# A change to a kernel

A Trainium2 kernel in raw Bass. Each change is traced through the code before it is run; then its result is given, and at the end why.

## The inputs

The reference program's inputs, by name, type and shape:

~~~text
x: float32 [6250, 256]
src: int32 [106250]
dst: int32 [106250]
edge_attr_128: float32 [106250, 128]
edge_weight1: float32 [106250, 1]
node_vec1: float32 [6250, 1]
node_vec1_n2: float32 [6250, 1]
L0_gnn_W1: float32 [256, 512]
L0_gnn_b1: float32 [512]
L0_gnn_g1: float32 [512]
L0_gnn_bt1: float32 [512]
L0_gnn_W2: float32 [512, 256]
L0_gnn_b2: float32 [256]
L0_gnn_g2: float32 [256]
L0_gnn_bt2: float32 [256]
L0_gnn_eps_gin: float32 []
L1_gnn_Wq: float32 [256, 256]
L1_gnn_bq: float32 [256]
L1_gnn_Wk: float32 [256, 256]
L1_gnn_bk: float32 [256]
L1_gnn_Wv: float32 [256, 256]
L1_gnn_bv: float32 [256]
L1_gnn_Wo: float32 [256, 256]
L1_gnn_bo: float32 [256]
L2_gnn_z_in: float32 [512, 256]
L2_gnn_z_out: float32 [512, 256]
L2_gnn_W_cent: float32 [1, 256]
L2_gnn_b_cent: float32 [256]
L2_gnn_W_vor: float32 [1, 256]
L2_gnn_b_vor: float32 [256]
L2_gnn_W_sum: float32 [128, 256]
L2_gnn_b_sum: float32 [256]
L3_gnn_W_in: float32 [256, 256]
L3_gnn_b_in: float32 [256]
L3_gnn_W_out: float32 [256, 256]
L3_gnn_b_out: float32 [256]
L3_gnn_W_ih: float32 [768, 512]
L3_gnn_b_ih: float32 [768]
L3_gnn_W_hh: float32 [768, 256]
L3_gnn_b_hh: float32 [768]
~~~

## The kernel

This version passes the check below. Parts that the changes do not touch are left out, as marked.

~~~python
import numpy as np
import concourse.bass as bass
from concourse import mybir
from contextlib import ExitStack
F32 = mybir.dt.float32
BF16 = mybir.dt.bfloat16
I32 = mybir.dt.int32
ALU = mybir.AluOpType
ACT = mybir.ActivationFunctionType
AX = mybir.AxisListType
P = 128
N, D, E, EA = 6250, 256, 106250, 128
HID = 2 * D
HEADS, HD = 8, 32
SCALE = 1.0 / float(np.sqrt(HD))
EPS = 1e-5
NW = -(-N // P)
NPAD = NW * P
TAIL = N - (NW - 1) * P
NC = -(-E // P) + 1
U = 16
IT = -(-(NC - 1 + NW - 1) // U)
STEPS = IT * U
# ... lines 24 to 27 left out
AW = D + HEADS
GROUPS = P // HEADS
# ... lines 30 to 39 left out
EW = EA + 1
# ... lines 41 to 46 left out
class Kit:
    pass
def sbuf(nc, ctx, name, shape, dt=F32):
    return ctx.enter_context(nc.sbuf_tensor(name, shape, dt))
class Arena:
    def __init__(self, region):
        self.region, self.at = region, 0
    def take(self, shape, dt=F32):
        words = int(np.prod(shape[1:])) * (2 if dt == BF16 else 4)
        words = -(-words // 4)
        part = self.region[0:shape[0], self.at:self.at + words]
        self.at += words
        assert self.at <= self.region.shape[1], (self.at, self.region.shape)
        if dt != F32:
            part = part.bitcast(dt)
        if len(shape) == 3:
            part = part.rearrange("p (a b) -> p a b", a=shape[1])
        if len(shape) == 4:
            part = part.rearrange("p (a b c) -> p a b c", a=shape[1], b=shape[2])
        return part
def psum(nc, ctx, name, shape, dt=F32):
    return ctx.enter_context(nc.psum_tensor(name, shape, dt))
def sems(nc, k, *names):
    new = [nc.alloc_semaphore(n) for n in names]
    k.stage_sems += new
    return new
# ... lines 73 to 86 left out
        room = Arena(k.big[:, :])
# ... lines 88 to 116 left out
        block = ctx.enter_context(nc.Block())
        @block.sync
        def _(sp):
            sp.dma_start(last_i[:, :], dst_rows[:, P - 1:P].rearrange("c o -> o c"),
                         allow_slow_non_contiguous=True).then_inc(s_last, 16)
            sp.dma_start(k.X, x_rows.rearrange("(w p) d -> p w d", p=P)).then_inc(s_x, 16)
            sp.dma_start(k.src_p, k.src_rows).then_inc(s_x, 16)
            sp.wait_ge(s_rel, 3 * RT)
            sp.dma_start(k.key_row[P:].rearrange("(t p e) -> p t e", p=P, e=P), key_f[:, :, :]).then_inc(s_rows, 16)
            sp.dma_start(k.key_row[P - 1:P].rearrange("(a b) -> a b", a=1), low_key[:, :]).then_inc(s_rows, 16)
            sp.wait_ge(s_rows, 32)
            sp.wait_ge(s_x, 32)
# ... lines 129 to 213 left out
def bin_positions(nc, k, ctx, room):
# ... lines 215 to 220 left out
    room = k.binning
# ... lines 222 to 228 left out
    total = room.take([NW, 1])
# ... lines 230 to 234 left out
    s_fill, s_filled, s_key, s_hot, s_counted, s_line, s_start, s_wins, s_spread, s_taken, s_row = sems(
        nc, k, *(f"bp_{n}" for n in ("fill", "filled", "key", "hot", "counted", "line", "start", "wins", "spread",
                                     "taken", "row")))
# ... lines 238 to 246 left out
    def tensor(pe):
        pe.wait_ge(s_key, 2)
        def count_bins(g):
            pe.wait_ge(s_hot, g + 1)
            for j in range(OCT):
                c = g * OCT + j
                ins = pe.matmul(counts[0:NW, c * 2 // NC, c % (NC // 2):c % (NC // 2) + 1], hot[:, g % 2, j, :],
# ... lines 254 to 263 left out
        def rank(g):
# ... lines 265 to 269 left out
            for j in range(OCT):
                c = g * OCT + j
                ins = pe.matmul(out[:, j * NW:(j + 1) * NW], base[:, c:c + 1].to_broadcast([NW, P]),
# ... lines 273 to 284 left out
    def vector(dve):
# ... lines 286 to 313 left out
        lines = {
# ... lines 315 to 332 left out
            20: lambda: (dve.wait_ge(s_wins, 2),
                         dve.tensor_scalar(k.bin_base.rearrange("p (h c) -> p h c", h=2), counts[:, :, 0:ROWS // 2], float(P),
                                           None, ALU.mult).then_inc(s_line, 1),
# ... lines 336 to 348 left out
    def finish(dve):
        dve.wait_ge(s_taken, 2 * OCTS)
        at = k.place
        part = bin_i
        dve.tensor_copy(at, places).then_inc(s_row, 1)
        dve.wait_ge(s_row, 3)
        dve.tensor_scalar(part, at, P - 1, 3, ALU.bitwise_and, ALU.logical_shift_left).then_inc(s_row, 1)
        dve.tensor_scalar(k.src_p, at, 7, OCT - 1, ALU.logical_shift_right, ALU.bitwise_and).then_inc(s_row, 1)
        dve.wait_ge(s_row, 5)
        dve.tensor_tensor(part, part, k.src_p, ALU.bitwise_or).then_inc(s_row, 1)
        dve.tensor_scalar(at, at, 10, 10, ALU.logical_shift_right, ALU.logical_shift_left).then_inc(s_row, 1)
        dve.wait_ge(s_row, 7)
        dve.tensor_tensor(at, at, part, ALU.bitwise_or).then_inc(s_row, 1)
    work.sync, work.tensor, work.vector, work.finish = sync, tensor, vector, finish
    return work
def first_gather(nc, k, table):
    width = D + 1
    with ExitStack() as ctx:
        room = Arena(k.side)
        ring = room.take([P, U, D + 1])
        onehot = room.take([P, HALF, P])
        sums = [psum(nc, ctx, f"l0_sums{i}", [P, 512]) for i in range(4)]
        s_zero, s_hot, s_sum, s_acc = sems(nc, k, *(f"l0_{n}" for n in ("zero", "hot", "sum", "acc")))
        s_row, row0 = k.s_row, k.rows_before
        k.rows_before += 16 * IT
        work = bin_positions(nc, k, ctx, room)
        block = ctx.enter_context(nc.Block())
        @block.gpsimd
        def _(pool):
            for s in range(STEPS):
                u = s % U
                if u % QUAD == 0 and s >= U:
                    pool.wait_ge(s_sum, s + QUAD - U)
                pool.indirect_dma_start(ring[:, u, 0:D], None, table, bass.IndirectOffsetOnAxis(
                    ap=k.idx[:, s:s + 1], axis=0)).then_inc(s_row[u], 16)
        @block.sync
        def _(sp):
            work.sync(sp, s_sum)
# ... lines 387 to 400 left out
        def _(dve):
# ... lines 402 to 405 left out
            def add(s, win):
# ... lines 407 to 409 left out
                here = k.acc[:, bass.ds(win * AW, width)]
                dve.tensor_tensor(here, sums[s % 4][:, 0:width], here, ALU.add).then_inc(s_acc, 1)
            dve.memset(ring[:, :, D:D + 1], 1.0).then_inc(s_zero, 1)
            hot(0)
            dve.memset(k.acc[:, :], 0.0)
# ... lines 415 to 419 left out
                    hot(s + QUAD)
                add(s, win[s % U])
                beside(s)
            work.finish(dve)
def node_window(w):
    return bass.ds(w * D, D)
def sum_window(w, width=D):
    return bass.ds(w * AW, width)
def over_windows(engine, *stages, slots=2):
    lead = -(-(slots + max(lag for _, lag in stages)) // PLACES) * PLACES
    def place(n):
        for function, lag in stages:
            if 0 <= n - lag < NW:
                function(n - lag, (n - lag) % slots, TAIL if n - lag == NW - 1 else P)
    for n in range(lead):
        place(n)
    for turn in range(0, (NW - 1 - lead) // PLACES):
        for part in range(PLACES):
            for function, lag in stages:
                function(turn * PLACES + (lead + part - lag), (part - lag) % slots, P)
    for n in range(NW - 1, NW + max(lag for _, lag in stages)):
        place(n)
def early(w, n):
    return isinstance(w, int) and w < n
def row_moments(dve, k, x, stats, chain, base):
    dve.bn_stats(stats[:, 0:6], x).then_inc(chain, 1)
# ... lines 446 to 541 stand in the diff
                sp.dma_start(nodes_in[:, 1, :], a["node_vec1"]).then_inc(s_w, 16)
                def send(w, slot, nodes):
                    sp.wait_ge(s_both, w + 1)
                    sp.dma_start(k.node_gates[bass.ds(w * P, P), :], both[:, slot, :]).then_inc(s_sent[slot], 16)
                over_windows(sp, (send, 0))
                sp.wait_ge(s_sent[0], 16 * (NW + 1) // 2)
                sp.wait_ge(s_sent[1], 16 * (NW // 2))
            @block.gpsimd
            def _(pool):
                def add_gates(w, slot, nodes):
                    pool.wait_ge(s_gate, w + 1)
                    if not early(w, 2):
                        pool.wait_ge(s_sent[slot], (w - slot) * 8)
                    pool.tensor_tensor(both[:, slot, :], gates[:, slot * 2, :], gates[:, slot * 2 + 1, :],
                                       ALU.add).then_inc(s_both, 1)
                over_windows(pool, (add_gates, 0))
# ... lines 558 to 571 stand in the diff
                        dve.wait_ge(s_both, w - 1)
                    for n in range(2):
# ... lines 574 to 581 stand in the diff
                dve.wait_ge(s_root, 1)
                dve.reciprocal(scale1[:, :], root1[:, :]).then_inc(s_norm1, 1)
                dve.tensor_tensor(mean1[:, :], moments[:, :, 0], cols[:, 0, :], ALU.add).then_inc(s_norm1, 1)
                dve.wait_ge(s_norm1, 6)
                dve.tensor_tensor(scale1[:, :], scale1[:, :], cols[:, 1, :], ALU.mult).then_inc(s_norm1, 1)
                dve.tensor_tensor(shift1[:, :], cols[:, 0, :], mean1[:, :], ALU.subtract).then_inc(s_norm1, 1)
                dve.wait_ge(s_norm1, 8)
                dve.tensor_tensor(shift1[:, :], shift1[:, :], scale1[:, :], ALU.mult).then_inc(s_norm1, 1)
                dve.wait_ge(s_norm1, 9)
# ... lines 591 to 610 stand in the diff
                def column_sums(w, slot, nodes):
                    pool.wait_ge(s_usq, w + 1)
                    pool.wait_ge(s_tot, w * 2 + 2)
                    pool.sem_inc(s_tick, 1)
                    pool.tensor_tensor(total[0:nodes, 0:D], total[0:nodes, 0:D], k.acc[0:nodes, sum_window(w)],
                                       ALU.add).then_inc(s_tot, 1)
                    pool.tensor_tensor(total[0:nodes, D:2 * D], total[0:nodes, D:2 * D], squares[0:nodes, slot, :],
                                       ALU.add).then_inc(s_tot, 1)
# ... lines 619 to 633 stand in the diff
                dve.wait_ge(s_row, 1)
                dve.tensor_tensor(scale, mean, mean, ALU.mult).then_inc(s_row, 1)
                dve.wait_ge(s_row, 2)
                dve.scalar_tensor_tensor(out=var, in0=tot_ps[:, D:2 * D], scalar=1.0 / N, in1=scale, op0=ALU.mult,
                                         op1=ALU.subtract).then_inc(s_row, 1)
                dve.wait_ge(s_row, 3)
                dve.tensor_scalar(var, var, 0.0, None, ALU.max).then_inc(s_row, 1)
                dve.wait_ge(s_root, 2)
                dve.reciprocal(var, shift).then_inc(s_row, 1)
                dve.wait_ge(s_row, 5)
                dve.tensor_tensor(scale, var, g2[:, :], ALU.mult).then_inc(s_row, 1)
                dve.wait_ge(s_row, 6)
                dve.tensor_tensor(mean, mean, scale, ALU.mult).then_inc(s_row, 1)
                dve.wait_ge(s_row, 7)
                dve.tensor_tensor(shift, bt2[:, :], mean, ALU.subtract).then_inc(s_row, 1)
                dve.wait_ge(s_bc, 1)
# ... lines 650 to 684 stand in the diff
                pe.matmul(bc_ps[:, :], k.ones[0:1, :], row[:, 2:4, :].rearrange("o a d -> o (a d)"),
                          start=True, stop=True).then_inc(s_bc, 1)
def gin_close_and_project(nc, k, a):
    with ExitStack() as ctx:
        room = Arena(k.sims[:, 2 * D:])
        wq = room.take([P, 2, D])
        wkv = room.take([P, 2, 2 * D])
        bias = room.take([P, 3 * D])
        new = room.take([P, 2, D])
        turned = room.take([P, 2, D])
        kv = room.take([P, 2, 2 * D])
        part = room.take([P, 2, D])
        stats = room.take([P, 2 * 9])
        zps = [psum(nc, ctx, f"qkv_z{i}", [P, 512]) for i in range(2)]
        qps = [psum(nc, ctx, f"qkv_q{i}", [P, 512]) for i in range(2)]
        kps = [psum(nc, ctx, f"qkv_k{i}", [P, 512]) for i in range(2)]
        x = k.X.rearrange("p w d -> p (w d)")
        s_w, s_part, s_res, s_mom, s_root, s_inv, s_new, s_kept, s_zps, s_zt, s_qkv, s_kv, s_tick = sems(
            nc, k, *(f"qkv_{n}" for n in ("w", "part", "res", "mom", "root", "inv", "new", "kept", "zps", "zt", "qkv",
                                          "kv", "tick")))
        s_out = sems(nc, k, "qkv_out0", "qkv_out1")
        block = ctx.enter_context(nc.Block())
        @block.sync
        def _(sp):
            sp.dma_start(wq[:, :, :], a["wq_t"].rearrange("(c p) m -> p c m", p=P)).then_inc(s_w, 16)
            sp.dma_start(wkv[:, :, 0:D], a["wk_t"].rearrange("(c p) m -> p c m", p=P)).then_inc(s_w, 16)
            sp.dma_start(wkv[:, :, D:], a["wv_t"].rearrange("(c p) m -> p c m", p=P)).then_inc(s_w, 16)
            for n, name in enumerate(("L1_gnn_bq", "L1_gnn_bk", "L1_gnn_bv")):
                sp.dma_start(bias[:, n * D:(n + 1) * D], a[name].to_broadcast([P, D])).then_inc(s_w, 16)
            def send(w, slot, nodes):
                sp.wait_ge(s_kv, w + 1)
                sp.dma_start(k.kv_rows[bass.ds(w * P, P), :], kv[:, slot, :]).then_inc(s_out[slot], 16)
            over_windows(sp, (send, 0))
# ... lines 718 to 720 left out
        def _(dve):
            dve.sem_inc(s_new, 2)
            dve.wait_ge(s_w, 16 * 6)
            def residual(w, slot, nodes):
                here = part[:, slot, :]
                dve.wait_ge(s_part, w * 2 + 2)
                dve.scalar_tensor_tensor(out=here, in0=here, scalar=0.0, in1=x[:, node_window(w)], op0=ALU.max,
                                         op1=ALU.add).then_inc(s_res, 1)
            def measure(w, slot, nodes):
                dve.wait_ge(s_res, w * 2 + 1)
                row_moments(dve, k, part[:, slot, :], stats[:, slot * 9:slot * 9 + 9], s_res, w * 2 + 1).then_inc(s_mom, 1)
            def scale(w, slot, nodes):
                st = stats[:, slot * 9:slot * 9 + 9]
                dve.wait_ge(s_root, w + 1)
                dve.reciprocal(st[:, 8:9], st[:, 8:9]).then_inc(s_inv, 1)
                dve.wait_ge(s_inv, w + 1)
                dve.wait_ge(s_zps, w + 1)
                dve.wait_ge(s_kept, w + 1)
                dve.tensor_scalar(new[:, slot, :], part[:, slot, :], st[:, 6:7], st[:, 8:9], ALU.subtract,
                                  ALU.mult).then_inc(s_new, 1)
            def bias_q(w, slot, nodes):
                dve.wait_ge(s_qkv, w + 3)
                dve.tensor_tensor(k.side[:, node_window(w)], qps[slot][:, 0:D], bias[:, 0:D], ALU.add)
            def bias_kv(w, slot, nodes):
                if not early(w, 2):
                    dve.wait_ge(s_out[slot], (w - slot) * 8)
                dve.tensor_tensor(kv[:, slot, :], kps[slot][:, :], bias[:, D:], ALU.add).then_inc(s_kv, 1)
            over_windows(dve, (scale, 2), (residual, 1), (bias_q, 5), (measure, 1), (bias_kv, 5))
        @block.gpsimd
        def _(pool):
            def norm(w, slot, nodes):
                here = part[:, slot, :]
                pool.wait_ge(s_new, w + 1)
                pool.sem_inc(s_tick, 1)
                pool.tensor_tensor(here, k.acc[:, sum_window(w)], k.norm2[:, 0:D], ALU.mult).then_inc(s_part, 1)
                pool.wait_ge(s_part, w * 2 + 1)
                pool.tensor_tensor(here, here, k.norm2[:, D:2 * D], ALU.add).then_inc(s_part, 1)
            over_windows(pool, (norm, 0))
        @block.tensor
        def _(pe):
            pe.sem_inc(s_zps, 2)
            pe.sem_inc(s_qkv, 2)
            pe.wait_ge(s_w, 16 * 6)
            def turn(w, slot, nodes):
                pe.wait_ge(s_new, w + 3)
                pe.wait_ge(s_zt, w + 1)
                for c in range(2):
                    ins = pe.transpose(zps[slot][:, c * P:(c + 1) * P], new[:, slot, c * P:(c + 1) * P], k.ident[:, :])
                ins.then_inc(s_zps, 1)
            def project(w, slot, nodes):
                pe.wait_ge(s_zt, w + 3)
# ... lines 772 to 778 left out
                for c in range(2):
                    ins = pe.matmul(kps[slot][:, :], turned[:, slot, c * P:(c + 1) * P], wkv[:, c, :], start=(c == 0),
                                    stop=(c == 1))
                ins.then_inc(s_qkv, 1)
            over_windows(pe, (turn, 3), (project, 4))
        @block.scalar
        def _(act):
            act.sem_inc(s_zt, 2)
            act.sem_inc(s_kept, 2)
            def keep(w, slot, nodes):
                act.wait_ge(s_new, w + 3)
                act.copy(x[:, node_window(w)], new[:, slot, :]).then_inc(s_kept, 1)
                act.wait_ge(s_zps, w + 3)
                act.wait_ge(s_qkv, w + 1)
                act.copy(turned[:, slot, :], zps[slot][:, 0:D]).then_inc(s_zt, 1)
            def root(w, slot, nodes):
                act.wait_ge(s_mom, w + 1)
                st = stats[:, slot * 9:slot * 9 + 9]
                act.activation(st[:, 8:9], st[:, 7:8], ACT.Sqrt, bias=k.eps[:, 0:1]).then_inc(s_root, 1)
            over_windows(act, (keep, 3), (root, 1))
def edge_scores(nc, k):
    with ExitStack() as ctx:
        room = Arena(k.acc)
# ... lines 802 to 807 left out
        tps = [psum(nc, ctx, f"es_t{i}", [P, 512]) for i in range(4)]
# ... lines 809 to 811 left out
        s_row, row0 = k.s_row, k.rows_before
        k.rows_before += 16 * IT
        block = ctx.enter_context(nc.Block())
        @block.gpsimd
        def _(pool):
            for s in range(STEPS):
                u = s % U
                if u % QUAD == 0:
                    pool.wait_ge(s_prod, s + QUAD)
                    pool.wait_ge(s_stored, s + QUAD)
                pool.indirect_dma_start(ring[:, u, :], None, k.kv_rows, bass.IndirectOffsetOnAxis(
                    ap=k.idx[:, s:s + 1], axis=0)).then_inc(s_row[u], 16)
# ... lines 824 to 839 left out
        def _(pe):
            def turn(it, u):
                pe.wait_ge(s_mark, it * U + (u + 1))
                pe.wait_ge(s_hot, it * U + (u + 1))
                pe.transpose(tps[u % 4][:, 0:P], by_edge[:, u % HALF, :], k.ident[:, :]).then_inc(s_turn, 1)
# ... lines 845 to 857 left out
        def _(act):
            act.sem_inc(s_hot, 4)
            for it in range(0, IT):
                for u in range(U):
                    act.wait_ge(s_turn, it * U + (HALF + u + 1))
                    act.wait_ge(s_q, it * U + (u + 1))
                    act.copy(onehot[:, u % 4, :], tps[u % 4][:, 0:P]).then_inc(s_hot, 1)
        @block.vector
        def _(dve):
# ... lines 867 to 875 left out
            def heads(it, u):
                dve.wait_ge(s_prod, it * U + (U + u + 1))
                at = (it * U + u) * HEADS
# ... lines 879 to 900 left out
        pool.indirect_dma_start(k.bin_rows, bass.IndirectOffsetOnAxis(ap=k.place[:, c:c + 1], axis=0),
                                k.staging[:, g % 2, j, :], None).then_inc(k.s_spread[g % 2], 16)
def softmax_weights(nc, k):
    T = 5
    STEPS_OF_SCAN = 9
    with ExitStack() as ctx:
        room = Arena(k.big[:, 0:NW * AW + NW * D - 2 * OCT * ER])
# ... lines 908 to 911 left out
        stage = room.take([P, T, P])
# ... lines 913 to 918 left out
        tps = [psum(nc, ctx, f"sm_t{i}", [P, P]) for i in range(T)]
        rps = psum(nc, ctx, "sm_r", [1, 2, P])
        cps = psum(nc, ctx, "sm_c", [P, 2])
        s_key, s_mask, s_stage, s_turn, s_in, s_c, s_edge, s_row, s_col, s_back, s_bturn, s_out = sems(
            nc, k, *(f"sm_{n}" for n in ("key", "mask", "stage", "turn", "in", "c", "edge", "row", "col", "back",
                                         "bturn", "out")))
        sims = k.sims.rearrange("p (g j h) -> p j g h", g=GROUPS, h=HEADS)
# ... lines 926 to 929 left out
        block = ctx.enter_context(nc.Block())
        @block.gpsimd
        def _(pool):
            for g in range(EARLY_OCTS):
                spread_oct(pool, k, g)
        @block.sync
        def _(sp):
            sp.dma_start(one, keys(0)).then_inc(s_key, 16)
            sp.dma_start(two, keys(-1)).then_inc(s_key, 16)
            for g in range(EARLY_OCTS // 2):
                load_oct(sp, k, g)
            sp.wait_ge(s_c, STEPS_OF_SCAN)
            sp.dma_start(three, keys(0)).then_inc(s_key, 16)
            sp.dma_start(two, keys(1)).then_inc(s_key, 16)
            for g in range(EARLY_OCTS // 2, EARLY_OCTS + 2):
                load_oct(sp, k, g)
# ... lines 946 to 962 left out
        def _(pe):
            pe.sem_inc(s_turn, T)
            def turn(base):
                for it in range(0, GS // T):
                    for u in range(T):
                        pe.wait_ge(s_stage, it * T + (base + T + u + 1))
                        pe.wait_ge(s_in if base == 0 else s_out, it * T + (u + 1))
                        pe.transpose(tps[u][:, :], stage[:, u, :], k.ident[:, :]).then_inc(s_turn, 1)
# ... lines 971 to 981 left out
        def _(dve):
# ... lines 983 to 1041 left out
            for it in range(0, GS // T):
                for u in range(T):
                    here = sims[:, bass.ds(it * T + u, 1), :, :].rearrange("p j g h -> p (j g) h")
# ... lines 1045 to 1047 left out
def weighted_sums(nc, k):
    with ExitStack() as ctx:
        room = Arena(k.side[:, 0:NW * D - 2 * OCT * ER])
# ... lines 1051 to 1057 left out
        block = ctx.enter_context(nc.Block())
        @block.sync
        def _(sp):
            for s in range(0, STEPS, 2):
                u = s % U
                if s >= U:
                    sp.wait_ge(s_weight, s + 2 - U)
                sp.dma_start(ring[:, u:u + 2, :], k.v_edge[s * P:(s + 2) * P, :].rearrange(
                    "(s p) d -> p s d", p=P)).then_inc(s_v[u // 2], 16)
        @block.scalar
        def _(act):
            for s in range(STEPS):
                if s >= 4:
                    act.wait_ge(s_sum, s - 3)
                act.copy(weighted[:, s % 4, D:], k.sims[:, s * HEADS:(s + 1) * HEADS]).then_inc(s_side, 1)
                g = EARLY_OCTS + 2 + s // 10
                if s % 10 == 9 and g < OCTS:
                    load_oct(act, k, g)
        @block.gpsimd
        def _(pool):
            for g in range(EARLY_OCTS, OCTS):
                spread_oct(pool, k, g)
            for n in range(2):
                pool.wait_ge(k.s_spread[n], 16 * OCT * OCTS // 2)
        @block.tensor
        def _(pe):
            for s in range(STEPS):
                pe.wait_ge(s_weight, s + 1)
                pe.wait_ge(s_side, s + 1)
                pe.wait_ge(s_hot, s + 1)
                if s >= 4:
                    pe.wait_ge(s_acc, s - 3)
                pe.matmul(sums[s % 4][:, 0:AW], onehot[:, s % HALF, :], weighted[:, s % 4, :],
                          start=True, stop=True).then_inc(s_sum, 1)
        @block.vector
        def _(dve):
# ... lines 1094 to 1107 left out
            def add(s, win):
# ... lines 1109 to 1111 left out
                here = k.acc[:, sum_window(win, AW)]
# ... lines 1113 to 1126 left out
def attr_sums(nc, k):
    RING = 3
    with ExitStack() as ctx:
        room = Arena(k.sims)
# ... lines 1131 to 1137 left out
        acc = k.attr_acc.rearrange("p w d -> p (w d)")
        block = ctx.enter_context(nc.Block())
        @block.sync
        def _(sp):
            for q in range(BIN_OCTS):
                if q >= RING:
                    sp.wait_ge(s_sum, (q - RING + 1) * OCT)
                    sp.wait_ge(s_src, 2 * (q - RING + 1))
                sp.dma_start(ring[:, q % RING, :, 0:ER], k.bin_rows[q * OCT * P:(q + 1) * OCT * P, :].rearrange(
                    "(p r) d -> p r d", p=P)).then_inc(s_in[q % RING], 16)
# ... lines 1148 to 1160 left out
        def _(dve):
# ... lines 1162 to 1173 left out
            def add(s, win):
# ... lines 1175 to 1177 left out
                here = acc[:, bass.ds(win * EW, EW)]
# ... lines 1179 to 1192 left out
def attend_close(nc, k, a):
    S = 4
    with ExitStack() as ctx:
        room = Arena(k.sims)
# ... lines 1197 to 1204 left out
        stats = room.take([P, S * 2 * 9])
# ... lines 1206 to 1212 left out
        part = sets.take([P, S, D])
        tps = [psum(nc, ctx, f"ac_t{i}", [P, 512]) for i in range(2)]
# ... lines 1215 to 1222 left out
        s_count, s_index, s_diag, s_bturn, s_bturned, s_proj, s_term, s_tick, s_fetched = sems(
# ... lines 1224 to 1226 left out
        block = ctx.enter_context(nc.Block())
        over = lambda engine, *stages: over_windows(engine, *stages, slots=S)
        turns = lambda w, slot, per: (w - slot) * (16 * per // S)
        moments = lambda slot, n: stats[:, (slot * 2 + n) * 9:(slot * 2 + n) * 9 + 9]
# ... lines 1231 to 1246 left out
        def _(pool):
# ... lines 1248 to 1255 left out
            def add_fetched(w, slot, nodes):
                here = z[:, slot * 2, :]
# ... lines 1258 to 1265 left out
        def _(pe):
            pe.wait_ge(s_w, 16 * 4)
            def turn(w, slot, nodes):
                pe.wait_ge(s_agg, w + 1)
                if not early(w, 2):
                    pe.wait_ge(s_turned, w - 1)
                for c in range(2):
                    ins = pe.transpose(tps[slot % 2][:, c * P:(c + 1) * P], agg[:, slot, c * P:(c + 1) * P], k.ident[:, :])
                ins.then_inc(s_turn, 1)
# ... lines 1275 to 1297 left out
        def _(act):
            def copy_turned(w, slot, nodes):
                act.wait_ge(s_turn, w + 1)
                if not early(w, S):
                    act.wait_ge(s_out, w - (S - 1))
                act.copy(agg_t[:, slot, :], tps[slot % 2][:, 0:D]).then_inc(s_turned, 1)
                act.wait_ge(s_bturn, w + 1)
                if not early(w, S):
                    act.wait_ge(s_proj, w - (S - 1))
                act.copy(sum_t[:, slot, :], sps[slot % 2][:, 0:P]).then_inc(s_bturned, 1)
            def first_root(w, slot, nodes):
                act.wait_ge(s_mom1, w + 1)
                act.activation(moments(slot, 0)[:, 8:9], moments(slot, 0)[:, 7:8], ACT.Sqrt, bias=quarter[:, 0:1],
                               scale=0.25).then_inc(s_root1, 1)
            def second_root(w, slot, nodes):
                act.wait_ge(s_mom2, w + 1)
                act.activation(moments(slot, 1)[:, 8:9], moments(slot, 1)[:, 7:8], ACT.Sqrt,
                               bias=k.eps[:, 0:1]).then_inc(s_root2, 1)
            over(act, (second_root, 3), (first_root, 2), (copy_turned, 0))
        @block.vector
        def _(dve):
# ... lines 1319 to 1356 left out
            def twice(w, slot, nodes):
                here, st = part[:, slot, :], moments(slot, 0)
                dve.wait_ge(s_inv1, w + 1)
                dve.tensor_scalar(here, here, st[:, 6:7], st[:, 8:9], ALU.subtract, ALU.mult).then_inc(s_two, 1)
            def add_terms(w, slot, nodes):
                here = part[:, slot, :]
# ... lines 1363 to 1377 left out
            def close(w, slot, nodes):
# ... lines 1379 to 1388 left out
    room = Arena(k.sims)
    w.hidden = room.take([P, 2, H3])
# ... lines 1391 to 1395 left out
def fold_weights(nc, k, a):
    w = k.gate = gate_weights(k)
    with ExitStack() as ctx:
        room = Arena(k.side)
# ... lines 1400 to 1404 left out
        s_w, s_wide, s_mm, s_read, s_share = sems(nc, k, "fw_w", "fw_wide", "fw_mm", "fw_read", "fw_share")
        block = ctx.enter_context(nc.Block())
        jobs = [(way, part) for way in range(2) for part in range(3)]
        @block.sync
        def _(sp):
            sp.dma_start(w_ih[:, :, :], a["w_ih_t"].rearrange("(c p) m -> p c m", p=P)).then_inc(s_w, 16)
            for n, name in enumerate(("in", "out")):
                sp.dma_start(w_dir[:, 2 * n:2 * n + 2, :],
                             a[f"L3_gnn_W_{name}"].rearrange("(c p) m -> p c m", p=P)).then_inc(s_w, 16)
                sp.dma_start(b_dir[:, 2 * n:2 * n + 2], a[f"L3_gnn_b_{name}"].rearrange("(c p) o -> p (c o)", p=P),
                             allow_slow_non_contiguous=True).then_inc(s_w, 16)
            sp.dma_start(w.hidden[:, :, :], a["w_hh_t"].rearrange("(c p) m -> p c m", p=P)).then_inc(s_w, 16)
            sp.wait_ge(s_w, 16 * 6)
        @block.tensor
        def _(pe):
            pe.wait_ge(s_w, 16 * 6)
            pe.wait_ge(s_wide, 4)
            for n, (way, part) in enumerate(jobs):
                if n >= 3:
                    pe.wait_ge(s_read, n - 2)
                for lo, hi in ((0, 2 * D), (2 * D, H3)):
                    for c in range(2):
                        left = b_wide[:, way * 2 + c, :] if part == 2 else w_dir[:, way * 2 + c, part * P:(part + 1) * P]
                        ins = pe.matmul(fps[n % 3][:, lo // (2 * D), 0:hi - lo], left, w_ih[:, way * 2 + c, lo:hi],
# ... lines 1429 to 1431 left out
        def _(act):
            for n, (way, part) in enumerate(jobs):
                act.wait_ge(s_mm, n + 1)
                to = w.ways_bias[:, way, :] if part == 2 else w.ways[:, way * 2 + part, :]
                act.copy(to, fps[n % 3][:, :, :].rearrange("p b d -> p (b d)")[:, 0:H3]).then_inc(s_read, 1)
        @block.vector
        def _(dve):
            dve.wait_ge(s_w, 16 * 6)
            for n in range(4):
                dve.tensor_scalar(b_wide[:, n, :], k.ones[:, :], b_dir[:, n:n + 1], None, ALU.mult).then_inc(s_wide, 1)
            for n, count in enumerate((k.count_in, k.count_out)):
                dve.tensor_scalar(w.met[:, n, :], count[:, :], 1.0, None, ALU.min)
                dve.tensor_scalar(w.share[:, n, :], count[:, :], 1.0, None, ALU.max).then_inc(s_share, 1)
            dve.wait_ge(s_share, 2)
            dve.reciprocal(w.share[:, :, :], w.share[:, :, :])
# ... lines 1447 to 1452 left out
    bias = room.take([P, 4 * D])
    bias_hh = room.take([P, 2 * D])
    tps = psum(nc, ctx, "gp_t", [P, 512])
# ... lines 1456 to 1540 left out
        room = Arena(k.side)
# ... lines 1542 to 1545 left out
        s_row, row0 = k.s_row, k.rows_before
# ... lines 1547 to 1549 left out
        block = ctx.enter_context(nc.Block())
        @block.gpsimd
        def _(pool):
            for t in range(2 * STEPS):
                u, s = t % U, t % STEPS
                index = k.idx2 if t < STEPS else k.idx
                if u % QUAD == 0 and t >= U:
                    pool.wait_ge(s_sum, t + QUAD - U)
                pool.indirect_dma_start(ring[:, u, :], None, k.x3_rows, bass.IndirectOffsetOnAxis(
                    ap=index[:, s:s + 1], axis=0)).then_inc(s_row[u], 16)
        @block.sync
        def _(sp):
            work.sync(sp)
        @block.scalar
        def _(act):
            work.scalar(act, s_acc)
# ... lines 1566 to 1607 left out
def gru_close(nc, k, a):
    w = k.gate
    S = 4
    GROUP = 4
    with ExitStack() as ctx:
        room = Arena(k.side)
# ... lines 1614 to 1617 left out
        part = room.take([P, S, D])
        stats = room.take([P, S * 6])
        moments_now = room.take([P, S * 2])
        moments = room.take([P, NW, 2])
        root = room.take([P, NW])
        tps = [psum(nc, ctx, f"gr_t{i}", [P, 512]) for i in range(2)]
# ... lines 1624 to 1631 left out
        block = ctx.enter_context(nc.Block())
# ... lines 1633 to 1652 left out
            def turn(w_, slot, nodes):
                pe.wait_ge(s_mean, w_ + 1)
                if not early(w_, 2):
                    pe.wait_ge(s_turned, w_ - 1)
                for c in range(2):
                    ins = pe.transpose(tps[slot % 2][:, c * P:(c + 1) * P], mean[:, slot, c * P:(c + 1) * P], k.ident[:, :])
                ins.then_inc(s_turn, 1)
# ... lines 1660 to 1681 left out
            def copy_turned(w_, slot, nodes):
                act.wait_ge(s_turn, w_ + 1)
                if not early(w_, S):
                    act.wait_ge(s_mm, w_ * 2 - (2 * S - 2))
                act.copy(mean_t[:, slot, :], tps[slot % 2][:, 0:D]).then_inc(s_turned, 1)
# ... lines 1687 to 1734 left out
        k.ctx = ctx
# ... lines 1736 to 1746 left out
        k.X = k.xs[:, :, :]
        k.big = sbuf(nc, ctx, "big", [P, NW * AW + NW * D])
        k.acc = k.big[:, 0:NW * AW]
        k.side = k.big[:, NW * AW:NW * AW + NW * D]
        k.sims = sbuf(nc, ctx, "sims", [P, STEPS * HEADS])[:, :]
# ... lines 1752 to 1766 left out
        k.ident = sbuf(nc, ctx, "ident", [P, P])
# ... lines 1768 to 1771 left out
        k.eps = sbuf(nc, ctx, "eps", [P, 1])
        k.stage_sems = []
        k.s_hold = nc.alloc_semaphore("s_hold")
        k.s_row = [nc.alloc_semaphore(f"s_row{u}") for u in range(U)]
        k.gate_bias = (a["L3_gnn_b_ih"], a["L3_gnn_b_hh"])
        k.s_z = [nc.alloc_semaphore(f"s_z{i}") for i in range(4)]
# ... lines 1778 to 1845 left out
~~~

## The check

Each version is built for the chip and then run in the instruction-level simulator with its race detector on. The run must end, and the outputs must be finite and agree with the reference within bounds. A version can fail by a data race, a semaphore race, a deadlock, NaN or inf, wrong values, a read of memory that it has not written, or a refusal by the build. The simulator fills memory that was never written with NaN and refuses most reads of bytes that still belong to an earlier tile. The race detector takes semaphore waits and drains, with what follows from them, as order. Queue order serves between TensorE's matmuls and transposes, except in the row-tile case below; on another engine it does not order a compute instruction's write after an earlier compute instruction's read, whatever the distance. It also counts as data races, when nothing orders them, two engines on one PSUM bank and 32-partition quadrant, reads included; two matmuls from different row tiles of one tiling mode into one bank and quadrant; and two Pool instructions in which different Q7 cores both read or both write the same 16 partitions, the cores being counted from each operand's start partition. A wait on an engine's compute instruction covers its earlier compute instructions. Most reads of SBUF or PSUM bytes last written under another tensor's name are refused, padding included.

## Change 1, to the kernel above

~~~diff
--- before.py
+++ after.py
@@ -446,96 +446,46 @@
     dve.wait_ge(chain, base + 1)
     dve.sem_inc(k.s_hold, 1)
     return dve.bn_aggr(stats[:, 6:8], stats[:, 0:6])
-def gin_front(nc, k, g, tag, t_free):
-    s_z, s_zps, s_zt, s_t = sems(nc, k, *(f"{tag}_{n}" for n in ("z", "zps", "zt", "t")))
-    x = k.X.rearrange("p w d -> p (w d)")
-    def combine(dve):
-        def stage(w, slot, nodes):
-            dve.wait_ge(s_zps, w + 1)
-            dve.scalar_tensor_tensor(out=g.z[:, slot, :], in0=x[:, node_window(w)], scalar=g.eps1[:, 0:1],
-                                     in1=k.acc[:, sum_window(w)], op0=ALU.mult, op1=ALU.add).then_inc(s_z, 1)
-        return stage
-    def turn(pe):
-        pe.sem_inc(s_zps, 2)
-        pe.sem_inc(s_t, 2)
-        def stage(w, slot, nodes):
-            pe.wait_ge(s_z, w + 1)
-            pe.wait_ge(s_zt, w + 1)
-            for c in range(2):
-                ins = pe.transpose(g.zps[slot][:, c * P:(c + 1) * P], g.z[:, slot, c * P:(c + 1) * P], k.ident[:, :])
-            ins.then_inc(s_zps, 1)
-        return stage
-    def copy_turned(act):
-        act.sem_inc(s_zt, 2)
-        def stage(w, slot, nodes):
-            act.wait_ge(s_zps, w + 3)
-            act.wait_ge(s_t, w + 1)
-            act.copy(g.zt[:, slot, :], g.zps[slot][:, 0:D]).then_inc(s_zt, 1)
-        return stage
-    def hidden(pe):
-        def stage(w, slot, nodes):
-            pe.wait_ge(s_zt, w + 3)
-            pe.wait_ge(t_free, w + 1)
-            for m in range(4):
-                for c in range(2):
-                    ins = pe.matmul(g.tps[slot][:, m * P:(m + 1) * P], g.w1[:, c, m * P:(m + 1) * P],
-                                    g.zt[:, slot, c * P:(c + 1) * P], start=(c == 0), stop=(c == 1))
-            ins.then_inc(s_t, 1)
-        return stage
-    return combine, turn, copy_turned, hidden, s_t
 def gin_mlp(nc, k, a):
     with ExitStack() as ctx:
-        g = Kit()
-        room = Arena(k.side)
-        g.w1 = room.take([P, 2, HID])
-        w2 = room.take([P, 4, D])
-        b2 = room.take([P, D])
-        cols = room.take([P, 3, 4])
-        g2 = room.take([1, D])
-        bt2 = room.take([1, D])
-        g.eps1 = room.take([P, 1])
-        g.z = room.take([P, 2, D])
-        g.zt = room.take([P, 2, D])
-        act1 = room.take([P, 2, HID])
-        part = room.take([P, 2, D])
-        squares = room.take([P, 2, D])
-        total = room.take([P, 2 * D])
+        fixed = Arena(k.sims[:, 2 * D:])
+        cols = fixed.take([P, 3, 4])
+        moments = fixed.take([P, 4, 2])
+        scale1 = fixed.take([P, 4])
+        shift1 = fixed.take([P, 4])
+        mean1 = fixed.take([P, 4])
+        root1 = fixed.take([P, 4])
+        room = Arena(fixed.region[:, fixed.at:])
+        w1 = room.take([P, 2, HID])
+        eps1 = room.take([P, 1])
+        z = room.take([P, 2, D])
+        zt = room.take([P, 2, D])
         stats = room.take([P, 4, NW * 6])
-        moments = room.take([P, 4, 2])
-        scale1 = room.take([P, 4])
-        shift1 = room.take([P, 4])
-        mean1 = room.take([P, 4])
-        root1 = room.take([P, 4])
-        row = room.take([1, 4, D])
         lines = room.take([P, 4, D])
         nodes_in = room.take([P, 2, NW])
         gates = room.take([P, 4, D])
         both = room.take([P, 2, D])
-        g.zps = [psum(nc, ctx, f"gin_z{i}", [P, 512]) for i in range(2)]
-        g.tps = [psum(nc, ctx, f"gin_t{i}", [P, 512]) for i in range(2)]
+        zps = [psum(nc, ctx, f"gin_z{i}", [P, 512]) for i in range(2)]
+        tps = [psum(nc, ctx, f"gin_t{i}", [P, 512]) for i in range(2)]
         ups = [psum(nc, ctx, f"gin_u{i}", [P, 512]) for i in range(2)]
         tot_ps = psum(nc, ctx, "gin_tot", [1, 512])
         bc_ps = psum(nc, ctx, "gin_bc", [P, 512])
         x = k.X.rearrange("p w d -> p (w d)")
-        s_w, s_eps, s_stat, s_norm1, s_act1, s_u, s_x, s_usum, s_usq, s_tot, s_row, s_bc, s_all, s_tick, \
-            s_root = sems(
-            nc, k, *(f"gin_{n}" for n in ("w", "eps", "stat", "norm1", "act1", "u", "x", "usum", "usq", "tot", "row",
-                                          "bc", "all", "tick", "root")))
+        halves = lambda w: (k.acc[:, sum_window(w)], k.side[:, node_window(w)])
+        s_w, s_eps, s_z, s_zps, s_zt, s_t, s_stat, s_kept, s_norm1, s_root = sems(
+            nc, k, *(f"gina_{n}" for n in ("w", "eps", "z", "zps", "zt", "t", "stat", "kept", "norm1", "root")))
+        s_w2, s_act1, s_x, s_u, s_usum, s_usq, s_tot, s_row, s_bc, s_all, s_tick = sems(
+            nc, k, *(f"ginb_{n}" for n in ("w", "act1", "x", "u", "usum", "usq", "tot", "row", "bc", "all", "tick")))
         s_line, s_gate, s_both = sems(nc, k, "ng_line", "ng_gate", "ng_both")
         s_sent = sems(nc, k, "ng_sent0", "ng_sent1")
-        combine, turn, copy_turned, hidden, s_t = gin_front(nc, k, g, "gina", s_stat)
         with nc.Block() as block:
             @block.sync
             def _(sp):
-                sp.dma_start(g.w1[:, :, :], a["L0_gnn_W1"].rearrange("(c p) m -> p c m", p=P)).then_inc(s_w, 16)
-                sp.dma_start(w2[:, :, :], a["L0_gnn_W2"].rearrange("(c p) m -> p c m", p=P)).then_inc(s_w, 16)
-                sp.dma_start(b2[:, :], a["L0_gnn_b2"].to_broadcast([P, D])).then_inc(s_w, 16)
+                sp.dma_start(w1[:, :, :], a["L0_gnn_W1"].rearrange("(c p) m -> p c m", p=P)).then_inc(s_w, 16)
+                sp.dma_start(eps1[:, :], a["L0_gnn_eps_gin"].to_broadcast([P, 1])).then_inc(s_w, 16)
                 for n, name in enumerate(("L0_gnn_b1", "L0_gnn_g1", "L0_gnn_bt1")):
                     sp.dma_start(cols[:, n, :], a[name].rearrange("o (c p) -> p (o c)", p=P),
                                  allow_slow_non_contiguous=True).then_inc(s_w, 16)
-                sp.dma_start(g2[:, :], a["L0_gnn_g2"]).then_inc(s_w, 16)
-                sp.dma_start(bt2[:, :], a["L0_gnn_bt2"]).then_inc(s_w, 16)
-                sp.dma_start(g.eps1[:, :], a["L0_gnn_eps_gin"].to_broadcast([P, 1])).then_inc(s_w, 16)
                 for n, name in enumerate(("W_cent", "b_cent", "W_vor", "b_vor")):
                     sp.dma_start(lines[:, n, :], a[f"L2_gnn_{name}"].to_broadcast([P, D])).then_inc(s_w, 16)
                 sp.dma_start(nodes_in[:, 0, :], a["node_vec1_n2"]).then_inc(s_w, 16)
@@ -558,14 +508,18 @@
             @block.vector
             def _(dve):
                 dve.tensor_copy(k.count_in[:, :], k.acc.rearrange("p (w d) -> p w d", d=AW)[:, :, D])
-                dve.wait_ge(s_w, 16 * 15)
-                dve.tensor_scalar(g.eps1[:, :], g.eps1[:, :], 1.0, None, ALU.add).then_inc(s_eps, 1)
-                dve.sem_inc(s_stat, 2)
+                dve.wait_ge(s_w, 16 * 11)
+                dve.tensor_scalar(eps1[:, :], eps1[:, :], 1.0, None, ALU.add).then_inc(s_eps, 1)
                 dve.wait_ge(s_eps, 1)
+                def combine(w, slot, nodes):
+                    if not early(w, 2):
+                        dve.wait_ge(s_zps, w - 1)
+                    dve.scalar_tensor_tensor(out=z[:, slot, :], in0=x[:, node_window(w)], scalar=eps1[:, 0:1],
+                                             in1=k.acc[:, sum_window(w)], op0=ALU.mult, op1=ALU.add).then_inc(s_z, 1)
                 def measure(w, slot, nodes):
-                    dve.wait_ge(s_t, w + 3)
+                    dve.wait_ge(s_t, w + 1)
                     for m in range(4):
-                        ins = dve.bn_stats(stats[:, m, bass.ds(w * 6, 6)], g.tps[slot][:, m * P:m * P + nodes])
+                        ins = dve.bn_stats(stats[:, m, bass.ds(w * 6, 6)], tps[slot][:, m * P:m * P + nodes])
                     ins.then_inc(s_stat, 1)
                 def line(w, slot, nodes):
                     if not early(w, 2):
@@ -574,8 +528,8 @@
                         dve.scalar_tensor_tensor(out=gates[:, slot * 2 + n, :], in0=lines[:, 2 * n, :],
                                                  scalar=nodes_in[:, n, bass.ds(w, 1)], in1=lines[:, 2 * n + 1, :],
                                                  op0=ALU.mult, op1=ALU.add).then_inc(s_line, 1)
-                over_windows(dve, (combine(dve), 0), (measure, 2), (line, 1))
-                dve.wait_ge(s_stat, NW + 2)
+                over_windows(dve, (combine, 0), (measure, 2), (line, 1))
+                dve.wait_ge(s_stat, NW)
                 for m in range(4):
                     dve.bn_aggr(moments[:, m, :], stats[:, m, :]).then_inc(s_norm1, 1)
                 dve.wait_ge(s_norm1, 4)
@@ -591,20 +545,60 @@
                 dve.tensor_tensor(shift1[:, :], shift1[:, :], cols[:, 2, :], ALU.add).then_inc(s_norm1, 1)
             @block.tensor
             def _(pe):
-                turn_z, hidden_t = turn(pe), hidden(pe)
-                pe.wait_ge(s_w, 16 * 15)
-                over_windows(pe, (turn_z, 0), (hidden_t, 1))
+                def turn(w, slot, nodes):
+                    pe.wait_ge(s_z, w + 1)
+                    if not early(w, 2):
+                        pe.wait_ge(s_zt, w - 1)
+                    for c in range(2):
+                        ins = pe.transpose(zps[slot][:, c * P:(c + 1) * P], z[:, slot, c * P:(c + 1) * P], k.ident[:, :])
+                    ins.then_inc(s_zps, 1)
+                def hidden(w, slot, nodes):
+                    pe.wait_ge(s_zt, w + 1)
+                    if not early(w, 2):
+                        pe.wait_ge(s_stat, w - 1)
+                        pe.wait_ge(s_kept, 2 * w - 2)
+                    for m in range(4):
+                        for c in range(2):
+                            ins = pe.matmul(tps[slot][:, m * P:(m + 1) * P], w1[:, c, m * P:(m + 1) * P],
+                                            zt[:, slot, c * P:(c + 1) * P], start=(c == 0), stop=(c == 1))
+                    ins.then_inc(s_t, 1)
+                pe.wait_ge(s_w, 16 * 11)
+                over_windows(pe, (turn, 0), (hidden, 1))
             @block.scalar
             def _(act):
                 def gate(w, slot, nodes):
                     act.wait_ge(s_line, w * 2 + 2)
                     act.activation(gates[:, slot * 2:slot * 2 + 2, :], gates[:, slot * 2:slot * 2 + 2, :],
                                    ACT.Sigmoid).then_inc(s_gate, 1)
-                over_windows(act, (gate, 2), (copy_turned(act), 0))
+                def copy_turned(w, slot, nodes):
+                    act.wait_ge(s_zps, w + 1)
+                    if not early(w, 2):
+                        act.wait_ge(s_t, w - 1)
+                    act.copy(zt[:, slot, :], zps[slot][:, 0:D]).then_inc(s_zt, 1)
+                def keep(w, slot, nodes):
+                    act.wait_ge(s_t, w + 1)
+                    for h, here in enumerate(halves(w)):
+                        act.copy(here, tps[slot][:, h * D:(h + 1) * D]).then_inc(s_kept, 1)
+                over_windows(act, (gate, 2), (copy_turned, 0), (keep, 2))
                 act.wait_ge(s_norm1, 4)
                 act.activation(root1[:, :], moments[:, :, 1], ACT.Sqrt, bias=k.eps[:, 0:1]).then_inc(s_root, 1)
-        combine, turn, copy_turned, hidden, s_t = gin_front(nc, k, g, "ginb", s_act1)
+        room = Arena(fixed.region[:, fixed.at:])
+        w2 = room.take([P, 4, D])
+        b2 = room.take([P, D])
+        g2 = room.take([1, D])
+        bt2 = room.take([1, D])
+        act1 = room.take([P, 2, HID])
+        part = room.take([P, 2, D])
+        squares = room.take([P, 2, D])
+        total = room.take([P, 2 * D])
+        row = room.take([1, 4, D])
         with nc.Block() as block:
+            @block.sync
+            def _(sp):
+                sp.dma_start(w2[:, :, :], a["L0_gnn_W2"].rearrange("(c p) m -> p c m", p=P)).then_inc(s_w2, 16)
+                sp.dma_start(b2[:, :], a["L0_gnn_b2"].to_broadcast([P, D])).then_inc(s_w2, 16)
+                sp.dma_start(g2[:, :], a["L0_gnn_g2"]).then_inc(s_w2, 16)
+                sp.dma_start(bt2[:, :], a["L0_gnn_bt2"]).then_inc(s_w2, 16)
             @block.gpsimd
             def _(pool):
                 pool.memset(total[:, :], 0.0).then_inc(s_tot, 2)
@@ -619,15 +613,20 @@
                 over_windows(pool, (column_sums, 4))
             @block.vector
             def _(dve):
-                dve.sem_inc(s_u, 2)
+                dve.wait_ge(s_w2, 16 * 4)
                 def close(w, slot, nodes):
-                    dve.wait_ge(s_x, w + 3)
+                    dve.wait_ge(s_x, w + 1)
+                    dve.tensor_tensor(part[:, slot, :], ups[slot][:, 0:D], x[:, node_window(w)], ALU.add).then_inc(s_u, 1)
+                    dve.wait_ge(s_u, w + 1)
+                    dve.tensor_tensor(k.acc[:, sum_window(w)], part[:, slot, :], b2[:, :], ALU.add).then_inc(s_usum, 1)
+                def square(w, slot, nodes):
                     dve.wait_ge(s_usum, w + 1)
-                    dve.tensor_tensor(part[:, slot, :], ups[slot][:, 0:D], x[:, node_window(w)], ALU.add).then_inc(s_u, 1)
-                    dve.wait_ge(s_u, w + 3)
-                    dve.tensor_tensor(k.acc[:, sum_window(w)], part[:, slot, :], b2[:, :], ALU.add).then_inc(s_usum, 1)
-                dve.sem_inc(s_usum, 2)
-                over_windows(dve, (combine(dve), 0), (close, 4))
+                    if not early(w, 2):
+                        dve.wait_ge(s_tot, w * 2)
+                    dve.sem_inc(k.s_hold, 1)
+                    dve.tensor_tensor(squares[:, slot, :], k.acc[:, sum_window(w)], k.acc[:, sum_window(w)],
+                                      ALU.mult).then_inc(s_usq, 1)
+                over_windows(dve, (close, 2), (square, 3))
                 mean, var, scale, shift = (row[:, n, :] for n in range(4))
                 dve.wait_ge(s_all, 1)
                 dve.tensor_scalar(mean, tot_ps[:, 0:D], 1.0 / N, None, ALU.mult).then_inc(s_row, 1)
@@ -650,35 +649,29 @@
                 dve.tensor_copy(k.norm2, bc_ps[:, :])
             @block.scalar
             def _(act):
-                act.sem_inc(s_act1, 2)
                 def activate(w, slot, nodes):
-                    act.wait_ge(s_t, w + 3)
-                    act.wait_ge(s_x, w + 1)
+                    if not early(w, 2):
+                        act.wait_ge(s_x, w - 1)
                     for m in range(4):
-                        ins = act.activation(act1[:, slot, m * P:(m + 1) * P], g.tps[slot][:, m * P:(m + 1) * P],
-                                             ACT.Relu, bias=shift1[:, m:m + 1], scale=scale1[:, m:m + 1])
+                        here = halves(w)[m // 2][:, m % 2 * P:(m % 2 + 1) * P]
+                        ins = act.activation(act1[:, slot, m * P:(m + 1) * P], here, ACT.Relu, bias=shift1[:, m:m + 1],
+                                             scale=scale1[:, m:m + 1])
                     ins.then_inc(s_act1, 1)
-                def square(w, slot, nodes):
-                    act.wait_ge(s_usum, w + 3)
-                    if not early(w, 2):
-                        act.wait_ge(s_tot, w * 2)
-                    act.sem_inc(k.s_hold, 1)
-                    act.activation(squares[:, slot, :], k.acc[:, sum_window(w)], ACT.Square).then_inc(s_usq, 1)
-                over_windows(act, (copy_turned(act), 0), (activate, 1), (square, 4))
+                over_windows(act, (activate, 0))
                 act.wait_ge(s_row, 4)
                 act.activation(row[:, 3, :], row[:, 1, :], ACT.Sqrt, bias=k.eps[0:1, 0:1]).then_inc(s_root, 1)
             @block.tensor
             def _(pe):
-                pe.sem_inc(s_x, 2)
-                turn_z, hidden_t = turn(pe), hidden(pe)
+                pe.wait_ge(s_w2, 16 * 4)
                 def product(w, slot, nodes):
-                    pe.wait_ge(s_act1, w + 3)
-                    pe.wait_ge(s_u, w + 1)
+                    pe.wait_ge(s_act1, w + 1)
+                    if not early(w, 2):
+                        pe.wait_ge(s_u, w - 1)
                     for m in range(4):
                         ins = pe.matmul(ups[slot][:, 0:D], act1[:, slot, m * P:(m + 1) * P], w2[:, m, :],
                                         start=(m == 0), stop=(m == 3))
                     ins.then_inc(s_x, 1)
-                over_windows(pe, (turn_z, 0), (hidden_t, 1), (product, 3))
+                over_windows(pe, (product, 1))
                 pe.wait_ge(s_tot, 2 * NW + 2)
                 pe.matmul(tot_ps[:, :], k.ones[:, 0:1], total[:, :], start=True, stop=True).then_inc(s_all, 1)
                 pe.wait_ge(s_row, 8)
~~~

### Trace

1. The hunks in order.
 - `gin_front` goes; its stages are inlined in `gin_mlp`.
 - Scratch moves from `k.side` to `k.sims[:, 2 * D:]`: a `fixed` arena, then one `room` per block over the same words.
 - Block 1 loads become `w1`, `eps1`, `cols`, `lines`, `nodes_in` on `s_w`.
 - DVE in block 1: `combine`, `measure`, and waits without preset credit.
 - PE and ACT in block 1: `turn`, `hidden`, `copy_turned`, plus a new `keep` copying `tps[slot]` into `halves(w)` (`k.acc`, `k.side`), counted on `s_kept`.
 - Block 2: four loads on `s_w2`; DVE runs `close` and a moved `square`; ACT `activate` reads `halves(w)`; PE's `over_windows` runs only `product`.

2. Constants: NW = 49, TAIL = 106, AW = 264, NC = 832, IT = 55, STEPS = 880. `sims` has 7040 words per partition, so `k.sims[:, 512:]` has 6528. `fixed` takes 12+8+4+4+4+4 = 36, leaving 6492. Block 1 takes 1024+1+512+512+1176+1024+98+1024+512 = 5883. Block 2 takes 1024+256+256+256+1024+512+512+512+1024 = 5376. Both fit the `Arena` assertion. PSUM is 2+2+2+1+1 = 8 banks, unchanged.

3. Loads. Block 1 issues 1+1+3+4+2 = 11 DMAs, matching `dve.wait_ge(s_w, 16 * 11)` and the PE wait. Block 2 issues four, matching `16 * 4` on DVE and PE. ACT reads only `shift1`, `scale1` and `halves`, none of which those four write. Pool touches `total` and `squares`, neither of them loaded. Overlaying block 2's `room` on block 1's words depends on the block boundary, whose code is not printed. Whether `k.binning` lies in `sims` is also left out.

4. Deadlock in block 1? On PE the order at place n is `turn(n)`, `hidden(n-1)`. On ACT it is `gate(n-2)`, `copy_turned(n)`, `keep(n-2)`. On DVE it is `combine(n)`, `measure(n-2)`, `line(n-1)`.
 At n = 0, `combine(0)` needs nothing, `turn(0)` needs `s_z` 1 and `copy_turned(0)` needs `s_zps` 1. At n = 1, `hidden(0)` needs `s_zt` 1. At n = 2, `keep(0)` and `measure(0)` need `s_t` 1.
 `hidden(2)` runs at n = 3 and needs `s_stat` 1 and `s_kept` 2, from `measure(0)` and `keep(0)` at n = 2. `keep(0)` follows `copy_turned(2)`, which needs `s_t` 1 and `s_zps` 3; `turn(2)` is queued before `hidden(1)`. At w = 48, `hidden` needs `s_kept` 94, from `keep(46)`. Every wait looks back to earlier work, so no cycle forms.

5. Buffer reuse in block 1. `z[slot]` is rewritten by `combine(w)` after `s_zps` w-1, meaning `turn(w-2)` is done. `zps[slot]` is rewritten after `s_zt` w-1. `zt[slot]` is rewritten after `s_t` w-1. Each count is exact: for w = 20, 19 increments include window 18.
 Could `keep(w)` overwrite the `acc` window before `combine(w)` has read it? `keep(w)` waits on `s_t` w+1, which follows `hidden(w)`, `copy_turned(w)`, `turn(w)` and `combine(w)` through `s_zt`, `s_zps` and `s_z`. That also covers the earlier `tensor_copy(k.count_in, ...)` on DVE, and that copy reads column D, which `keep` does not write. Closed.

6. Who touches `tps[slot]` in block 1? PE writes it in `hidden(w)`, guarded against both readers of window w-2. The readers of window w are:
 `dve.wait_ge(s_t, w + 1)` then `dve.bn_stats(stats[:, m, ...], tps[slot][:, m * P:m * P + nodes])`, and
 `act.wait_ge(s_t, w + 1)` then `act.copy(here, tps[slot][:, h * D:(h + 1) * D])`.
 Each `tps` tensor is [P, 512] fp32, which is 2 KiB and one bank. Both readers span all 128 partitions, so every quadrant is shared. Does anything order the two engines?

7. Look for an order with w = 0. On ACT at n = 2: `gate(0)` waits for `s_line` 2, which `line(0)` gives on DVE at n = 1, before `measure(0)`. `copy_turned(2)` waits for `s_zps` 3, which follows `turn(2)` and `combine(2)`. On DVE, `combine(2)` is queued directly before `measure(0)`, so this places `keep(0)` after `combine(2)` and says nothing about `measure(0)`. `keep(0)` has no wait on `s_stat`.
 In the other direction, `measure(0)` waits only on `s_t` 1; nothing before it on DVE waits for `s_kept`. `line(1)`, at n = 2, follows `measure(0)`. Neither path orders the pair.

8. A middle window, w = 20: ACT passes `gate(20)` (`line(20)`, DVE n = 21) and `copy_turned(22)` (`combine(22)`, DVE n = 22, directly ahead of `measure(20)`). Both engines then need only `s_t` 21. In the last window, w = 48, the `bn_stats` run covers 106 columns, but still every partition and the same bank, `tps[0]`. The `s_stat` and `s_kept` waits sit on PE and protect only the next `hidden`. All 49 windows have the unordered pair.

9. Are two reads harmless? The check counts two engines on one bank and quadrant, reads included. The Trainium skill's PSUM page agrees: ScalarE-read against VectorE-read raised `PSUM_COLLISION` on every execute, whether the bytes matched or the columns were disjoint. This is therefore a real fault, not only a detector's rule.

10. Block 2, briefly. `activate(w)` reads `halves(w)` from SBUF, so `tps` is no longer used there. `close(w)` overwrites `acc` after `s_x` w+1, hence after `activate(w)`. `part[slot]` is rewritten by `close(w)` after `square(w-2)` has waited for `s_usum` w-1, which covers the earlier read. `square(w)` needs `s_tot` 2w, equal to the memset's 2 plus 2(w-1) from `column_sums(w-2)`. `ups[slot]` is guarded by `s_u` w-1. No further fault appears.

11. `square` is now a DVE `tensor_tensor` with both inputs in SBUF, the same window, hence the same start quadrant; legal. ACT `copy` from PSUM to SBUF is legal.

12. Weighing: the arithmetic, space and counts hold. The unordered `bn_stats` and `act.copy` on one PSUM bank are present from window 0 in block 1, before anything else questionable is reached. The forecast is a data race reported between DVE `measure` and ACT `keep` on `gin_t0` or `gin_t1`.

Verdict before the run: it fails with a data race (chance of passing: 4 in 100).

### Result

The version failed with a data race.

~~~text
PsumBankConflict: PSUM bank conflict (core 0): Activation READ(gin_t0) and the earlier DVE READ(gin_t0) both use PSUM bank 2, partitions 0-31, and nothing orders them: the earlier instruction is DVE instruction #1604 and engine Activation is only synchronized with DVE instructions through #1600.
Prior Instruction I-20542 : DVE BNStats out=[dt.float32@sims_set+3479:[[7040, 128], [1, 6]]] in=[dt.float32@gin_t0_set+384:[[512, 128], [1, 128]]]  update:S[gina_stat]++1
Current Instruction I-21778 : ACT TensorCopy wait:S[gina_t]>=1 out=[dt.float32@big_set:[[25480, 128], [1, 256]]] in=[dt.float32@gin_t0_set:[[512, 128], [1, 256]]]  update:S[gina_kept]++1
~~~

## Trying a fix

Steps 6 and 7 found this fault. Stats offset 3479 = 2597 + 3 * 294 makes I-20542 `measure(0)`'s last `bn_stats`; `keep(0)` waits only for `gina_t`. Synchronization ends at #1600, four before #1604, fitting `combine(2)`. `keep` needs `s_stat` w + 1; no other printed pair has this slip.

~~~diff
--- before.py
+++ after.py
@@ -578,4 +578,5 @@
                 def keep(w, slot, nodes):
                     act.wait_ge(s_t, w + 1)
+                    act.wait_ge(s_stat, w + 1)
                     for h, here in enumerate(halves(w)):
                         act.copy(here, tps[slot][:, h * D:(h + 1) * D]).then_inc(s_kept, 1)
~~~

`measure(w)` raises `s_stat` to w + 1 on its last read, so both copies of `keep(w)` follow all four `bn_stats`. `measure(w)` depends on `s_t` and older gate work, never on `keep(w)`, so no cycle forms. Space and increment totals stay the same, and the uncounted increments come later from the same DVE queue. The remaining risk is a fault in block 2 or in left-out code that the first one hid. Chance of passing: 87 in 100.

The patched version passed the check.

The run confirms that ordering `keep(w)` behind `measure(w)` removes the report and that no other fault fails the check; the patched version was not run on a chip. The patch cures the fault and gives up the overlap of the two readers. `hidden`'s wait on `s_stat` is now implied by its `s_kept` wait. The reverse wait, `measure(w)` on `s_kept` 2w + 2, would also order the pair; it was not run.

## Why change 1 failed

Two engines' reads of one PSUM bank and quadrant need an order between them. That rule comes from the check and its message, and the Trainium skill's PSUM page agrees.

Before the change, only DVE read `g.tps` in block 1 and only ACT read it in block 2.

The results on a chip could be wrong too, where the two reads overlap in time: that page measured such overlaps ending in `PSUM_COLLISION` with mostly wrong reads. This kernel on a chip: not run.

The trace in hindsight. Steps 6 to 9 decided it. The sums 5883, 5376 and 36, the count of 11 loads and the `s_kept` value 94 recount correctly. One clause in step 3 is false: ACT in block 2 reads more than `shift1`, `scale1` and `halves`, since its closing `act.activation` also reads `row[:, 1, :]` and `k.eps`. The four loads write neither, so that step's conclusion stands. One clause in step 8 is also false: not every wait on `s_stat` sits on PE, since DVE has `dve.wait_ge(s_stat, NW)` before `bn_aggr`. That wait comes after every `measure` on DVE and holds back no `keep`, so the pair is unordered all the same.

Step 3 left two doubts on unprinted lines: the block boundary under the overlaid `room`, and where `k.binning` lies. The patched version keeps the same layout and loads, so neither fails the check; the chip is not settled by that. Steps 4, 10 and 11 named no second fault, and the patched version's pass agrees with them.

To carry over. When a change adds a second engine's read of a PSUM bank and quadrant, look for an order between the two readers, by one wait or by a chain of waits: a shared wait on the producer and later waits by the next writer do not order them, and read against read on one bank and quadrant can still collide.
